# A change to a kernel

A Trainium2 kernel in raw Bass. Each change is traced through the code before it is run; then its result is given, and at the end why.

## The inputs

From the reference program:

~~~python
kernel_name = 'mk_sandwich_d2_jaxref_r8_be8f3e'
~~~

The reference program's inputs, by name, type and shape:

~~~text
L0_attn_x: float32 [4, 1024, 128]
L0_attn_Wqkv: float32 [384, 128]
L0_attn_Wout: float32 [128, 128]
L0_ffn_w_ln1: float32 [128]
L0_ffn_Wq: float32 [128, 1024]
L0_ffn_Wkva: float32 [128, 48]
L0_ffn_Wkvb: float32 [16, 512]
L0_ffn_Wo: float32 [1024, 128]
L0_ffn_w_ln2: float32 [128]
L0_ffn_Wgate: float32 [128, 8]
L0_ffn_expert_bias: float32 [8]
L0_ffn_Wg: float32 [8, 128, 64]
L0_ffn_Wu: float32 [8, 128, 64]
L0_ffn_Wd: float32 [8, 64, 128]
L0_ffn_sWg: float32 [1, 128, 64]
L0_ffn_sWu: float32 [1, 128, 64]
L0_ffn_sWd: float32 [1, 64, 128]
L1_attn_w_qkv: float32 [128, 384]
L1_ffn_U1: float32 [128, 32]
L1_ffn_V1: float32 [32, 512]
L1_ffn_b1: float32 [512]
L1_ffn_U2: float32 [512, 32]
L1_ffn_V2: float32 [32, 128]
L1_ffn_b2: float32 [128]
~~~

## The kernel

This version passes the check below. Parts that the changes do not touch are left out, as marked.

~~~python
from contextlib import ExitStack
import concourse.bass as bass
from concourse import mybir
import numpy as np
P = 128
F32 = mybir.dt.float32
BF16 = mybir.dt.bfloat16
ALU = mybir.AluOpType
ACT = mybir.ActivationFunctionType
AX_X = mybir.AxisListType.X
BATCH, T, C = 4, 1024, 128
TOK = BATCH * T
TILES = TOK // P
CH = 512
CT = CH // P
HALVES = T // CH
KB = T // P
HEADS, QUAD = 16, 4
NQ = HEADS // QUAD
ITEMS = BATCH * NQ
UNIT = CH
ROWS_P = (KB * (KB + 1) // 2) * P // UNIT
UNITS = ROWS_P * QUAD
VW = 32
EPS = 1e-5
BASE = 1
NEG = -1e30
QTERM = (0, 0, 0, 1, 1, 2)
KTERM = (0, 1, 2, 0, 1, 0)
LAT, ROPE, MD = 16, 32, 48
EXPERTS, TOPK, INNER = 8, 2, 64
PAIRS = EXPERTS // 2
# ... lines 33 to 35 left out
    units = []
    for g in range(ROWS_P):
        segs = []
        for off, (k, q) in enumerate(blocks[4 * g:4 * g + 4]):
# ... lines 40 to 43 left out
        units.append([tuple(s) for s in segs])
# ... lines 45 to 48 left out
    units = []
    for g in range(ROWS_P):
        segs = []
        for off, (q, k) in enumerate(blocks[4 * g:4 * g + 4]):
# ... lines 53 to 56 left out
        units.append([tuple(s) for s in segs])
    return units
S_UNITS = key_major_units()
M_UNITS = query_major_units()
def build(nc, ins, consts, out):
    stack = ExitStack()
    with stack:
# ... lines 64 to 66 left out
        def sem(name):
            phase_sems.append(nc.alloc_semaphore(name=name))
            nc.sync.sem_inc(phase_sems[-1], BASE)
            return phase_sems[-1]
# ... lines 71 to 76 left out
        def wait_alone(eng, semaphore, value, *others):
            pairs = [(x, v + BASE if isinstance(v, int) else eng.to_reg(v + BASE))
                     for x, v in ((semaphore, value), *others)]
            eng.wait_ge(semaphore, BASE + 1)
            for x, v in pairs:
                eng.wait_ge(x, v)
        q8_d = scratch("q8_d", [ITEMS, 2, 3, 8, 2, T], BF16)
        k8_d = scratch("k8_d", [ITEMS, 2, 3, 8, 2, T], BF16)
        v8_d = scratch("v8_d", [TOK, HEADS * VW])
        qm_d = scratch("qm_d", [ITEMS, 3, MD, QUAD, T], BF16)
        vm_d = scratch("vm_d", [TOK, VW])
        mx_d = scratch("mx_d", [ITEMS, 3, QUAD, T], BF16)
        o_d = scratch("o_d", [ITEMS, P, T])
# ... lines 90 to 94 left out
        zero_f = sb("zero_f", [P, P])
# ... lines 96 to 101 left out
        ps = stack.enter_context(nc.psum_tensor("ps", [P, 8, UNIT], F32))
        pmax = sb("pmax", [P, QUAD, KB, 2])
        mx_sb = sb("mx_sb", [P, 2, QUAD * KB])
        MR = QUAD * KB
        mx_turned = sb("mx_turned", [P, MR])
        m_parts = sb("m_parts", [P, 2, 3, MR], BF16)
        m_rest = sb("m_rest", [P, MR])
        o_sb = sb("o_sb", [P, 1, T])
        kterm_d = [scratch(f"kterm{c}_d", [BATCH, 2 * MD, T], BF16) for c in range(3)]
        NB = 4
        q_buf = sb("q_buf", [P, NB, 3 * QUAD * T], BF16)
        k_buf = sb("k_buf", [P, NB, 3 * T], BF16)
        v_buf = sb("v_buf", [P, NB, KB * QUAD * VW])
# ... lines 115 to 139 left out
            def _(sp):
                sp.dma_start(x_res[:, :, :], ins["x"].rearrange("b (t p) c -> p (b t) c", p=P)).then_inc(ld_w, 16)
                for n, w in w_sb.items():
                    sp.dma_start(w[tuple(slice(None) for _ in w.shape)], consts[n]).then_inc(ld_w, 16)
                sp.wait_ge(ld_w, 16 * (1 + len(w_sb)) + BASE)
# ... lines 145 to 172 left out
            def _(dve):
                dve.wait_ge(fold_mm, 1 + BASE)
                for half in range(2):
                    for qd in range(2):
                        nc.vector.tensor_copy(
                            wabs[:, half, qd, :, :],
                            ps[:, 0, (half * 8 + qd * 4) * LAT:(half * 8 + qd * 4 + 4) * LAT]
                            .rearrange("p (h r) -> p r h", h=QUAD))
                dve.wait_ge(fold_mm, 2 + BASE)
                nc.vector.tensor_copy(wout_m[:, 0, :], ps[:, 1, 0:C])
                nc.vector.tensor_copy(wout_m[:, 1, :], ps[:, 2, 0:C])
# ... lines 184 to 251 left out
        def run_chunks(eng, body, front=(), rest=None):
# ... lines 253 to 306 left out
                def _(pool):
                    with pool.Fori(0, BATCH) as b:
                        for u in range(2):
                            norm.inverse(pool, b, u)
                        for u in range(2):
                            for s in range(2):
                                pool.wait_ge(s_p2, 4 * b + 2 * u + s + 1 + BASE)
                                nc.gpsimd.tensor_tensor(parts[:, u, s, 2, :], rest[:, u, s, :], parts[:, u, s, 1, :],
                                                        ALU.subtract).then_inc(s_p3, 1)
# ... lines 316 to 368 left out
        def attention(name, scale, latent, has_max, clip):
            S_BANKS, M_BANKS = (4, 2) if has_max else (6, 0)
# ... lines 371 to 383 left out
            s_s = sem(nm + "_s")
            s_e = sem(nm + "_e")
            s_clip = sem(nm + "_clip")
            s_sel = sem(nm + "_sel")
            s_pv = sem(nm + "_pv")
            s_oc = sem(nm + "_oc")
            s_ost = sem(nm + "_ost")
            s_m = sem(nm + "_m")
            s_mr = sem(nm + "_mr")
            s_pm = sem(nm + "_pm")
            s_mT = sem(nm + "_mT")
            s_m1 = sem(nm + "_m1")
            s_m2 = sem(nm + "_m2")
            s_m3 = sem(nm + "_m3")
            s_m4 = sem(nm + "_m4")
            s_mst = sem(nm + "_mst")
            s_one = sem(nm + "_one")
            s_oneld = [sem(nm + f"_oneld{h}") for h in range(2)]
            s_pi = sem(nm + "_pi")
# ... lines 403 to 416 left out
            def slot(i, off=0):
                return (i + off) % NB
            def uses(b, i, off=0):
                return b + (i + off) // NB + 1
            def run_items(eng, item, first=None, rest=None):
                if first is not None:
                    first()
                item(0, 0, 0)
                with eng.Fori(0, BATCH - 1) as b:
                    for i in range(1, NQ + 1):
                        item(b, i, None)
                for i in range(1, NQ):
                    item(BATCH - 1, i, (BATCH - 1) * NQ + i)
                if rest is not None:
                    rest()
            def count_of(eng, b, i):
                if isinstance(b, int):
                    return b * NQ + i
                count = eng.alloc_register()
                eng.reg_mov(count, b * NQ + i)
                return eng.snap(count, donate=True, min_val=i, max_val=(BATCH - 2) * NQ + i)
            with nc.Block() as block:
                @block.sync
                def _(sp):
# ... lines 441 to 518 left out
                    def item(b, i, last):
                        n = b * NQ + i
                        if last is None or last + 2 < ITEMS:
                            sp.wait_ge(s_s, UNITS * n + BASE)
                            load(b, i, 2)
                        if last != 0:
                            store(n - 1)
                        if has_max and (last is None or last + 1 < ITEMS):
                            maxima(b, i, 1)
                    def store(n):
                        sp.wait_ge(s_oc, n + 1 + BASE)
                        sp.dma_start(o_d[bass.ds(n, 1), :, :].rearrange("n p t -> (n p) t"), o_sb[:, 0, :])\
                            .then_inc(s_ost, 16)
# ... lines 532 to 534 left out
                def _(pe):
                    def score_unit(n, i, t):
                        g, j = divmod(t, QUAD)
                        bank = s_bank0 + t % S_BANKS
                        s = slot(i)
                        pe.wait_ge(s_e, UNITS * n + t + 1 + BASE)
                        for k, q0, nq, off in S_UNITS[g]:
                            o = ps[:, bank, off * P:(off + nq) * P]
                            if latent:
                                for c in range(3):
                                    mm = nc.tensor.matmul(o, ks[0:97, s, c, k * P:(k + 1) * P],
                                                          qs[0:97, s, c, j, q0 * P:(q0 + nq) * P],
                                                          start=(c == 0), stop=(c == 2))
                            else:
                                mm = nc.tensor.matmul(o, qs[:, s, 1, j // 2, k * P:(k + 1) * P],
# ... lines 550 to 552 left out
                    def max_unit(m, b, i, off, k):
# ... lines 554 to 559 left out
                        bank = m_bank0 + k % M_BANKS
                        for q, k0, nk, o_, _ in M_UNITS[g]:
                            o = ps[:, bank, o_ * P:(o_ + nk) * P]
                            has_diag = k0 + nk - 1 == q
                            if latent:
                                mm = nc.tensor.matmul(o, qs[0:96, s, 0, j, q * P:(q + 1) * P],
                                                      ks[0:96, s, 0, k0 * P:(k0 + nk) * P],
                                                      start=True, stop=not has_diag, skip_group_check=True)
                            else:
                                mm = nc.tensor.matmul(o, qs[:, s, 0, j, q * P:(q + 1) * P],
                                                      qs[:, s, 1, j // 2, k0 * P:(k0 + nk) * P],
                                                      start=True, stop=not has_diag, skip_group_check=True)
                            if has_diag:
                                mm = nc.tensor.matmul(ps[:, bank, (o_ + nk - 1) * P:(o_ + nk) * P],
                                                      ident_bf[:, :], causal_bf[:, :], start=False, stop=True,
                                                      skip_group_check=True)
                        mm.then_inc(s_m, 1)
                    def value_row(n, i, g):
# ... lines 578 to 584 left out
                        for k, q0, nq, off in S_UNITS[g]:
                            for bank, lo, hi in ((0, 0, 4), (1, 4, 8)):
# ... lines 587 to 589 left out
                                for j in range(QUAD):
                                    v = vs[:, s, k, 0:VW] if latent else vs[:, s, k, j * VW:(j + 1) * VW]
                                    mm = nc.tensor.matmul(
# ... lines 593 to 595 left out
                                        skip_group_check=True)
                        mm.then_inc(s_pv, 1)
                    def first():
# ... lines 599 to 610 left out
                    def item(b, i, last):
# ... lines 612 to 627 left out
                def _(act):
                    def item(b, i, last):
                        n = b * NQ + i
                        for t in range(UNITS):
                            g, j = divmod(t, QUAD)
                            act.wait_ge(s_s, UNITS * n + t + 1 + BASE)
                            if j == 0:
                                act.wait_ge(s_pv, ROWS_P * n + g + 1 + BASE)
                            nc.scalar.activation(pr_buf[:, (g % PRING) * QUAD + j, :],
                                                 ps[:, s_bank0 + t % S_BANKS, :], ACT.Exp, scale=scale)\
                                .then_inc(s_e, 1)
                    run_items(act, item, lambda: act.sem_inc(s_e, S_BANKS))
                @block.gpsimd
                def _(pool):
                    def item(b, i, last):
                        n = b * NQ + i
                        for t in range(UNITS):
                            g, j = divmod(t, QUAD)
                            for k, q0, nq, off in diag[g]:
                                if clip:
                                    wait_alone(pool, s_clip, UNITS * n + t + 1)
                                else:
                                    wait_alone(pool, s_e, UNITS * n + t + 1 + S_BANKS)
                                blk = pr_buf[:, (g % PRING) * QUAD + j, off * P:(off + 1) * P]
                                nc.gpsimd.affine_select(out=blk, in_=blk, compare_op=ALU.is_ge, fill=0.0, base=0,
                                                        pattern=[[1, P]], channel_multiplier=-1).then_inc(s_sel, 1)
                    if has_max and not latent:
                        nc.gpsimd.memset(minus_one, -1.0).then_inc(s_one, 1)
# ... lines 656 to 659 left out
                def _(dve):
                    def reduce_unit(m, i, off, k):
                        j, g = divmod(k, ROWS_P)
                        n = m + off
                        dve.wait_ge(s_m, UNITS * n + k + 1 + BASE)
                        if k == 0:
                            dve.wait_ge(s_pm, n + BASE)
                        bank = m_bank0 + k % M_BANKS
# ... lines 668 to 670 left out
                        r.then_inc(s_mr, 1)
                        if k == UNITS - 1:
                            dve.wait_ge(s_mr, UNITS * (n + 1) + M_BANKS + BASE)
                            if not (isinstance(n, int) and n == 0):
                                dve.wait_ge(s_mT, n + BASE)
                            nc.vector.tensor_reduce(mx_sb[:, (i + off) % 2, :],
                                                    pmax[:, :, :, :].rearrange("p j q a -> p (j q) a"),
                                                    AX_X, ALU.max).then_inc(s_pm, 1)
                    def split_maxima(m, i, off):
                        n = m + off
                        mp = m_parts[:, (i + off) % 2, :, :]
                        dve.wait_ge(s_pm, n + 1 + BASE)
                        dve.wait_ge(s_m4, n + BASE)
                        nc.vector.transpose(mx_turned[:, :], mx_sb[:, (i + off) % 2, :]).then_inc(s_mT, 1)
                        dve.wait_ge(s_mT, n + 1 + BASE)
                        dve.wait_ge(s_mst, 16 * (P // MR) * n + BASE)
                        nc.vector.tensor_copy(mp[:, 0, :], mx_turned[:, :]).then_inc(s_m1, 1)
                        dve.wait_ge(s_m1, n + 1 + BASE)
                        nc.vector.tensor_tensor(m_rest[:, :], mx_turned[:, :], mp[:, 0, :], ALU.subtract)\
                            .then_inc(s_m2, 1)
                        dve.wait_ge(s_m2, n + 1 + BASE)
                        nc.vector.tensor_copy(mp[:, 1, :], m_rest[:, :]).then_inc(s_m3, 1)
                        dve.wait_ge(s_m3, n + 1 + BASE)
                        nc.vector.tensor_tensor(mp[:, 2, :], m_rest[:, :], mp[:, 1, :], ALU.subtract)\
                            .then_inc(s_m4, 1)
                    def first():
                        if not latent:
                            clear(dve, (0, 1), s_clear[0])
                        if has_max:
                            dve.sem_inc(s_mr, M_BANKS)
                            nc.vector.memset(pmax[:, :, :, :], -3.0e38).then_inc(s_pi, 1)
                            if latent:
                                nc.vector.memset(ks[96:97, :, :, :], -1.0).then_inc(s_one, 1)
                            dve.wait_ge(s_pi, 1 + BASE)
                            for k in range(UNITS):
                                reduce_unit(0, 0, 0, k)
                            split_maxima(0, 0, 0)
                            for k in range(LEAD):
                                reduce_unit(0, 0, 1, k)
                    def copy_outputs(n):
                        dve.wait_ge(s_pv, ROWS_P * (n + 1) + PRING + BASE)
                        dve.wait_ge(s_ost, 16 * n + BASE)
                        nc.vector.tensor_copy(o_sb[:, 0, :].rearrange("p (a t) -> p a t", a=2),
                                              ps[:, o_bank:o_bank + 2, :]).then_inc(s_oc, 1)
                    def item(b, i, last):
                        n = count_of(dve, b, i)
                        for t in range(UNITS):
                            g, j = divmod(t, QUAD)
                            if clip:
                                dve.wait_ge(s_e, UNITS * n + t + 1 + S_BANKS + BASE)
                                p = pr_buf[:, (g % PRING) * QUAD + j, :]
                                nc.vector.tensor_scalar(p, p, float(np.exp(-10.0)), float(np.exp(10.0)),
                                                        ALU.max, ALU.min).then_inc(s_clip, 1)
                            if has_max:
                                for off, k in m_events(t, last):
                                    reduce_unit(n, i, off, k)
                                if t == UNITS - LEAD + 1 and (last is None or last + 1 < ITEMS):
                                    split_maxima(n, i, 1)
# ... lines 729 to 734 stand in the diff
            oT = work(2, NQ, CH)
            rden = work(2, CT, HEADS)
            on = work(2, CT, C)
            onT = work(2, CH)
            y = work(2, CT, C)
            s_ld = [sem(f"{name}_ld{u}") for u in range(2)]
            s_T = sem(name + "_T")
            s_rd = sem(name + "_rd")
            s_on = sem(name + "_on")
            s_T2 = sem(name + "_T2")
            s_c2 = sem(name + "_c2")
            s_y = sem(name + "_y")
            s_yc = sem(name + "_yc")
            s_res = sem(name + "_res")
            banks = (0, 1, 6, 7)
            with nc.Block() as block:
                @block.sync
                def _(sp):
                    def load(b, u, ahead):
                        sp.wait_ge(s_T, 8 * b + 4 * u + 1 + BASE)
                        sp.dma_start(oT[:, u, :, :],
                                     o_d[bass.ds(b * NQ, NQ), :, u * CH:(u + 1) * CH]
                                     .rearrange("n p t -> p n t")).then_inc(s_ld[u], 16)
                    run_chunks(sp, load)
                @block.tensor
                def _(pe):
                    pe.sem_inc(s_T, CT + 1)
                    if wo is not None:
                        pe.sem_inc(s_T2, 2)
                    def turn_outputs(b, u):
                        pe.wait_ge(s_ld[u], 16 * (b + 1) + BASE)
# ... lines 766 to 787 left out
                def _(act):
                    def body(b, u, ahead):
                        act.wait_ge(s_T2, 2 * b + u + 3 + BASE)
                        act.wait_ge(s_y, 2 * b + BASE)
                        nc.scalar.activation(onT[:, u, :], ps[:, 2 + u, :], ACT.Copy).then_inc(s_c2, 1)
                        act.wait_ge(s_y, 2 * b + u + 1 + BASE)
                        act.wait_ge(s_res, 2 * b + u + 1 + BASE)
                        nc.scalar.activation(y[:, u, :, :].rearrange("p a b -> p (a b)"), ps[:, 4 + u, :],
                                             ACT.Copy).then_inc(s_yc, 1)
                    if wo is not None:
                        run_chunks(act, body)
                @block.gpsimd
                def _(pool):
                    run_chunks(pool, lambda b, u, ahead: norm.inverse(pool, b, u))
                @block.vector
                def _(dve):
                    dve.sem_inc(s_on, CT)
                    dve.sem_inc(s_res, 2)
# ... lines 806 to 836 left out
                    def add(b, u):
# ... lines 838 to 843 left out
        def project_latent():
# ... lines 845 to 850 left out
            JOBS = 7
# ... lines 852 to 854 left out
            rest = work(JOBS, CH)
# ... lines 856 to 880 left out
            def behind(u, j, d):
                at = u * JOBS + j - d
# ... lines 883 to 886 left out
            with nc.Block() as block:
                @block.vector
                def _(dve):
# ... lines 890 to 900 left out
                    def third_part(b, u, j):
                        n, r, rows, rot = job(b, u, j)
# ... lines 903 to 905 left out
                    def jobs(b, u, ahead):
# ... lines 907 to 911 left out
                        for j in range(JOBS):
                            n, r, rows, rot = job(b, u, j)
# ... lines 914 to 934 left out
                def _(pool):
# ... lines 936 to 938 left out
                    def first_rest(b, u, j):
                        n, r, rows, rot = job(b, u, j)
# ... lines 941 to 1083 left out
                def _(sp):
                    def load(b, u, ahead):
                        sp.wait_ge(s_T, 8 * b + 4 * u + 1 + BASE)
                        sp.dma_start(oT[:, u, :, :],
                                     o_d[bass.ds(b * NQ, NQ), :, u * CH:(u + 1) * CH]
                                     .rearrange("n p t -> p n t")).then_inc(s_ld[u], 16)
                        sp.wait_ge(s_x2, 2 * b + u + 1 + BASE)
                        sp.dma_start(xx[:, u, :, :],
                                     xx_d[bass.ds(b * T + u * CH, CH), :].rearrange("(t p) c -> p t c", p=P))\
                            .then_inc(s_xx[u], 16)
                    run_chunks(sp, load)
# ... lines 1095 to 1126 left out
                def _(act):
                    def body(b, u, ahead):
                        for half in range(2):
                            act.wait_ge(s_T2, 4 * b + 2 * u + half + 4 + BASE)
                            act.wait_ge(s_y, 2 * b + BASE)
                            nc.scalar.activation(onT[:, u, half, :], ps[:, 2 + 2 * u + half, :], ACT.Copy)\
                                .then_inc(s_c2, 1)
                    run_chunks(act, body)
# ... lines 1135 to 1158 left out
        def experts():
# ... lines 1160 to 1163 left out
            GP = PAIRS + 1
# ... lines 1165 to 1198 left out
            with nc.Block() as block:
# ... lines 1200 to 1240 left out
                def _(pool):
                    pool.sem_inc(rms.s_go, 1)
                    def front(b):
                        for u in range(2):
                            rms.inverse(pool, b, u)
                    def body(b, following):
                        if following is not None:
                            front(following)
                        for u in range(2):
                            norm.inverse(pool, b, u)
                    run_sequences(pool, body, front)
                @block.tensor
                def _(pe):
# ... lines 1254 to 1278 left out
                    def body(b, following):
# ... lines 1280 to 1296 left out
                        for u in range(2):
# ... lines 1298 to 1300 left out
                            for t in range(CT):
                                for j in range(GP):
                                    rows = P if j < PAIRS else INNER
# ... lines 1304 to 1311 left out
                def _(dve):
                    dve.sem_inc(s_h, 2)
                    def gate(b, u):
# ... lines 1315 to 1319 left out
                        pr = prob[:, u, :, :]
# ... lines 1321 to 1358 left out
                    def body(b, following):
                        for u in range(2):
                            dve.wait_ge(s_z, 2 * b + BASE)
                            for j in range(GP):
                                n = 2 * GP * b + GP * u + j
                                rows = P if j < PAIRS else INNER
# ... lines 1365 to 1389 left out
        def low_rank_ffn():
# ... lines 1391 to 1412 left out
            with nc.Block() as block:
                @block.vector
                def _(dve):
# ... lines 1416 to 1423 left out
                    def body(b, u, ahead):
# ... lines 1425 to 1436 left out
                        nc.vector.tensor_tensor(tiles_of(x_res, b, u), tiles_of(x_res, b, u), y[:, u, :, :],
                                                ALU.add).then_inc(s_res, 1)
                    run_chunks(dve, body, (front, lambda b, u: front(0, 1)))
                @block.gpsimd
                def _(pool):
                    def body(b, u, ahead):
                        if not isinstance(b, int):
                            norm.inverse(pool, b + 1, u)
                        norm2.inverse(pool, b, u)
                    run_chunks(pool, body, (lambda b, u: norm.inverse(pool, 0, 0),
                                            lambda b, u: norm.inverse(pool, 0, 1)))
                @block.tensor
                def _(pe):
                    pe.sem_inc(s_h, FB + 1)
                    pe.sem_inc(s_y, 2)
# ... lines 1452 to 1479 left out
                def _(act):
                    act.sem_inc(s_gl, FB)
                    def copy_turned(b, u):
                        act.wait_ge(s_T, 2 * b + u + 1 + BASE)
                        act.wait_ge(s_h, FB * (2 * b + u) + 1 + BASE)
                        nc.scalar.activation(xnT[:, u, :], ps[:, u, :], ACT.Copy).then_inc(s_xT, 1)
                    def body(b, u, ahead):
                        act.wait_ge(s_y, 2 * b + u + 1 + BASE)
                        for f in range(FB):
                            act.wait_ge(s_h, FB * (2 * b + u + 1) + f + 2 + BASE)
                            nc.scalar.activation(hT[:, u, f, :], ps[:, h_bank0 + f, :], ACT.Gelu_apprx_tanh,
                                                 bias=w_sb["b1"][:, f:f + 1]).then_inc(s_gl, 1)
                        if ahead is not None:
                            copy_turned(*ahead)
                    run_chunks(act, body, (copy_turned,))
                @block.sync
                def _(sp):
                    def body(b, u, ahead):
                        sp.wait_ge(s_res, 2 * b + u + 1 + BASE)
                        sp.dma_start(out.rearrange("b (t p) c -> p (b t) c", p=P)
                                     [:, bass.ds((b * HALVES + u) * CT, CT), :],
                                     tiles_of(x_res, b, u)).then_inc(s_st[u], 16)
                    run_chunks(sp, body)
                    for u in range(2):
                        sp.wait_ge(s_st[u], 16 * BATCH + BASE)
# ... lines 1505 to 1511 stand in the diff
        project_latent()
        end_phase()
        attention("am", 0.125, latent=True, has_max=True, clip=False)
        end_phase()
        finish_latent()
        end_phase()
        experts()
# ... lines 1519 to 1525 stand in the diff
        low_rank_ffn()
        end_phase()
def lay_out(inputs):
    a = {k: np.asarray(v) for k, v in inputs.items()}
    f = np.float32
    order = np.arange(C).reshape(NQ, 2, 2, 8).transpose(0, 2, 3, 1).reshape(-1)
    w0, w1 = a["L0_attn_Wqkv"].T, a["L1_attn_w_qkv"]
    c = {
        "wq0": w0[:, 0:C][:, order], "wk0": w0[:, C:2 * C][:, order], "wv0": w0[:, 2 * C:],
        "wq1": w1[:, 0:C][:, order], "wk1": w1[:, C:2 * C][:, order], "wv1": w1[:, 2 * C:],
        "wout0": a["L0_attn_Wout"].T,
    }
    wq = a["L0_ffn_Wq"].reshape(C, HEADS, 64)
    c["wq_nope"] = wq[:, :, 0:32].transpose(2, 1, 0)
    rope = wq[:, :, 32:].reshape(C, NQ, QUAD, 32).transpose(0, 1, 3, 2)
    swap = np.arange(32).reshape(16, 2)[:, ::-1].reshape(-1)
    c["wq_rope"] = rope.reshape(C, NQ, P)
    c["wq_rope_sw"] = rope[:, :, swap].reshape(C, NQ, P)
    c["wkva"] = a["L0_ffn_Wkva"]
    c["wkva_sw"] = np.concatenate([a["L0_ffn_Wkva"][:, 0:LAT], a["L0_ffn_Wkva"][:, LAT + swap]], axis=1)
    wkvb = a["L0_ffn_Wkvb"].reshape(LAT, HEADS, 32)
    z = np.zeros((32, HEADS, P), f)
    for h in range(HEADS):
        z[:, h, (h % 8) * LAT:(h % 8 + 1) * LAT] = wkvb[:, h].T
# ... lines 1550 to 1554 left out
    c["bias"] = np.broadcast_to(a["L0_ffn_expert_bias"], (P, EXPERTS))
# ... lines 1556 to 1586 left out
~~~

## The check

Each version is built for the chip and then run in the instruction-level simulator with its race detector on. The run must end, and the outputs must be finite and agree with the reference within bounds. A version can fail by a data race, a semaphore race, a deadlock, NaN or inf, wrong values, a read of memory that it has not written, or a refusal by the build. The simulator fills memory that was never written with NaN and refuses most reads of bytes that still belong to an earlier tile.

## Change 1, to the kernel above

~~~diff
--- before.py
+++ after.py
@@ -729,6 +729,353 @@
                             if t == QUAD - 1 and last != 0:
                                 copy_outputs(n - 1)
                     run_items(dve, item, first, lambda: copy_outputs(ITEMS - 1))
+        def attention8(name, scale, has_max, clip):
+            PAIRS_I = 2 * ROWS_P
+            NSB = 2 if has_max else 3
+            LEAD = 3
+            PLAG, PRING = 2, 4
+            assert NQ % PRING == 0
+            o_bank, s_bank0, m_bank0, M_BANKS = 0, 2, 6, 2
+            DIMS = 48
+            KROWS = DIMS + 3 if has_max else DIMS
+            n_loads = 2 * (6 + 3) + 1
+            qs = q_buf[:, :, 0:2 * T].rearrange("p n (a t) -> p n a t", a=2)
+            ks = q_buf[:, :, 2 * T:4 * T].rearrange("p n (a t) -> p n a t", a=2)
+            vs = v_buf[:, :, :].rearrange("p n (k w) -> p n k w", k=KB)
+            spare = k_buf[:, :, :].rearrange("p n t -> p (n t)").bitcast(F32)
+            o_two = spare[:, 0:2 * T].rearrange("p (a t) -> p a t", a=2)
+            mask_f = spare[:, 2 * T:2 * T + CH]
+            junk = spare[:, 2 * T + CH:2 * T + 2 * CH]
+            minus_one = spare[0:3, 2 * T + 2 * CH:2 * T + 4 * CH].bitcast(BF16)[:, 0:2 * T]
+            ring = q_buf[:, 0:2, 4 * T:12 * T].bitcast(F32).rearrange("p n (u t) -> p n u t", t=UNIT)
+            def units(i, g, j, cnt=1):
+                at = ((ROWS_P * i + g) % PRING) * QUAD + j
+                return ring[:, at // 8, at % 8:at % 8 + cnt, :]
+            nm = name
+            s_ld = [sem(f"{nm}_ld{s}") for s in range(NB)]
+            s_mrow = [sem(f"{nm}_mrow{s}") for s in range(NB)]
+            s_s = sem(nm + "_s")
+            s_e = sem(nm + "_e")
+            s_clip = sem(nm + "_clip")
+            s_sel = sem(nm + "_sel")
+            s_pv = sem(nm + "_pv")
+            s_oc = sem(nm + "_oc")
+            s_ost = sem(nm + "_ost")
+            s_m = sem(nm + "_m")
+            s_mr = sem(nm + "_mr")
+            s_pm = sem(nm + "_pm")
+            s_mT = sem(nm + "_mT")
+            s_m1 = sem(nm + "_m1")
+            s_m2 = sem(nm + "_m2")
+            s_m3 = sem(nm + "_m3")
+            s_m4 = sem(nm + "_m4")
+            s_mst = sem(nm + "_mst")
+            s_one = sem(nm + "_one")
+            s_oneld = sem(nm + "_oneld")
+            s_pi = sem(nm + "_pi")
+            diag = [[s for s in unit if s[0] == s[1]] for unit in S_UNITS]
+            diags_before = [sum(2 * len(d) for d in diag[:g]) for g in range(ROWS_P + 1)]
+            DIAGS = diags_before[-1]
+            def slot(i, off=0):
+                return (i + off) % NB
+            def uses(b, i, off=0):
+                return b + (i + off) // NB + 1
+            def run_items(eng, item, first=None, rest=None):
+                if first is not None:
+                    first()
+                item(0, 0, 0)
+                with eng.Fori(0, BATCH - 1) as b:
+                    for i in range(1, NQ + 1):
+                        item(b, i, None)
+                for i in range(1, NQ):
+                    item(BATCH - 1, i, (BATCH - 1) * NQ + i)
+                if rest is not None:
+                    rest()
+            def count_of(eng, b, i):
+                if isinstance(b, int):
+                    return b * NQ + i
+                count = eng.alloc_register()
+                eng.reg_mov(count, b * NQ + i)
+                return eng.snap(count, donate=True, min_val=i, max_val=(BATCH - 2) * NQ + i)
+            def max_row(g, last):
+                off, r = divmod(g + LEAD, ROWS_P)
+                if last is not None and last + 1 + off >= ITEMS:
+                    return None
+                return 1 + off, r
+            with nc.Block() as block:
+                @block.sync
+                def _(sp):
+                    def load(b, i, off):
+                        s = slot(i, off)
+                        n = b * NQ + i + off
+                        seq = b + (i + off) // NQ
+                        quad = (i + off) % NQ
+                        for pr in range(2):
+                            for t in range(6):
+                                sp.dma_start(qs[64 * pr + 8 * t:64 * pr + 8 * t + 8, s, :, :],
+                                             q8_d[bass.ds(n, 1), pr, QTERM[t], :, :, :]
+                                             .rearrange("n d h t -> (n d) h t")).then_inc(s_ld[s], 16)
+                            for t0, cnt in ((0, 3), (3, 2), (5, 1)):
+                                sp.dma_start(
+                                    ks[64 * pr + 8 * t0:64 * pr + 8 * (t0 + cnt), s, :, :],
+                                    k8_d[bass.ds(n, 1), pr, 0:cnt, :, :, :]
+                                    .rearrange("n c d h t -> (n c d) h t")).then_inc(s_ld[s], 16)
+                        sp.dma_start(vs[:, s, :, :],
+                                     v8_d[bass.ds(seq * T, T), quad * QUAD * VW:(quad + 1) * QUAD * VW]
+                                     .rearrange("(k p) w -> p k w", p=P)).then_inc(s_ld[s], 16)
+                    def maxima(b, i, off):
+                        n = b * NQ + i + off
+                        s = slot(i, off)
+                        sp.wait_ge(s_m4, n + 1 + BASE)
+                        for a in range(P // MR):
+                            sp.dma_start(mx_d[bass.ds(n, 1), :, :, :]
+                                         .rearrange("n c h (k a q) -> a (n h k) c q", a=P // MR, q=MR)[a],
+                                         m_parts[MR * a:MR * (a + 1), (i + off) % 2, :, :]).then_inc(s_mst, 16)
+                        sp.wait_ge(s_mst, 16 * (P // MR) * (n + 1) + BASE)
+                        for pr in range(2):
+                            sp.dma_start(qs[64 * pr + DIMS:64 * pr + KROWS, s, :, :],
+                                         mx_d[bass.ds(n, 1), :, :, :]
+                                         .rearrange("n c (a r) t -> (n c) a r t", r=2)[:, :, pr, :])\
+                                .then_inc(s_mrow[s], 16)
+                    def first():
+                        sp.sem_inc(s_ost, 16)
+                        load(0, 0, 0)
+                        load(0, 0, 1)
+                        if has_max:
+                            sp.wait_ge(s_one, 1 + BASE)
+                            for s in range(NB):
+                                for pr in range(2):
+                                    sp.dma_start(ks[64 * pr + DIMS:64 * pr + KROWS, s, :, :],
+                                                 minus_one.rearrange("p (a t) -> p a t", a=2))\
+                                        .then_inc(s_oneld, 16)
+                            maxima(0, 0, 0)
+                    def item(b, i, last):
+                        n = b * NQ + i
+                        if last is None or last + 2 < ITEMS:
+                            sp.wait_ge(s_s, PAIRS_I * n + BASE)
+                            load(b, i, 2)
+                        if last != 0:
+                            store(n - 1, (i + 1) % 2)
+                        if has_max and (last is None or last + 1 < ITEMS):
+                            maxima(b, i, 1)
+                    def store(n, half):
+                        sp.wait_ge(s_oc, n + 1 + BASE)
+                        sp.dma_start(o_d[bass.ds(n, 1), :, :].rearrange("n p t -> (n p) t"), o_two[:, half, :])\
+                            .then_inc(s_ost, 16)
+                    run_items(sp, item, first, lambda: store(ITEMS - 1, 1))
+                    sp.wait_ge(s_ost, 16 * (ITEMS + 1) + BASE)
+                @block.tensor
+                def _(pe):
+                    def score_pair(n, i, g, p):
+                        t = 2 * g + p
+                        bank = s_bank0 + 2 * (t % NSB)
+                        s = slot(i)
+                        wait_alone(pe, s_e, PAIRS_I * n + t + 1)
+                        for k, q0, nq, off in S_UNITS[g]:
+                            for pr in range(2):
+                                rows = slice(64 * pr, 64 * pr + KROWS)
+                                mm = nc.tensor.matmul(ps[:, bank + pr, off * P:(off + nq) * P],
+                                                      ks[rows, s, p, k * P:(k + 1) * P],
+                                                      qs[rows, s, p, q0 * P:(q0 + nq) * P],
+                                                      start=True, stop=True)
+                        mm.then_inc(s_s, 1)
+                    def max_unit(m, b, i, off, g, j):
+                        n = m + off
+                        s = slot(i, off)
+                        p, pr = divmod(j, 2)
+                        rows = slice(64 * pr, 64 * pr + DIMS)
+                        if g == 0 and j == 0:
+                            pe.wait_ge(s_ld[s], 16 * n_loads * uses(b, i, off) + BASE)
+                        wait_alone(pe, s_mr, UNITS * n + QUAD * g + j + 1)
+                        for q, k0, nk, o_, _ in M_UNITS[g]:
+                            mm = nc.tensor.matmul(ps[:, m_bank0 + j % M_BANKS, o_ * P:(o_ + nk) * P],
+                                                  qs[rows, s, p, q * P:(q + 1) * P],
+                                                  ks[rows, s, p, k0 * P:(k0 + nk) * P],
+                                                  start=True, stop=True)
+                        mm.then_inc(s_m, 1)
+                    def value_row(n, i, g, part=None):
+                        s = slot(i)
+                        if part != 1:
+                            if clip:
+                                pe.wait_ge(s_clip, PAIRS_I * n + 2 * (g + 1) + BASE)
+                            else:
+                                pe.wait_ge(s_e, PAIRS_I * n + 2 * (g + 1) + NSB + BASE)
+                            pe.wait_ge(s_sel, DIAGS * n + diags_before[g + 1] + BASE)
+                            if g == 0:
+                                pe.wait_ge(s_oc, n + BASE)
+                        for k, q0, nq, off in S_UNITS[g]:
+                            for bank, lo, hi in ((0, 0, 4), (1, 4, 8)):
+                                a, z = max(q0, lo), min(q0 + nq, hi)
+                                if a >= z:
+                                    continue
+                                for j in range(QUAD):
+                                    mm = nc.tensor.matmul(
+                                        ps[VW * j:VW * (j + 1), o_bank + bank, (a - lo) * P:(z - lo) * P],
+                                        vs[:, s, k, j * VW:(j + 1) * VW],
+                                        units(i, g, j)[:, 0, (off + a - q0) * P:(off + z - q0) * P],
+                                        start=(k == 0), stop=(k == hi - 1), tile_position=(0, VW * j),
+                                        skip_group_check=True)
+                        mm.then_inc(s_pv, 1)
+                    def max_units(n, b, i, off, g, which):
+                        for j in which:
+                            max_unit(n, b, i, off, g, j)
+                    def first():
+                        pe.sem_inc(s_pv, PRING)
+                        if has_max:
+                            for g in range(ROWS_P):
+                                max_units(0, 0, 0, 0, g, range(QUAD))
+                            for g in range(LEAD):
+                                max_units(0, 0, 0, 1, g, range(QUAD))
+                            pe.wait_ge(s_oneld, 16 * 2 * NB + BASE)
+                    def item(b, i, last):
+                        s = slot(i)
+                        n = count_of(pe, b, i)
+                        if has_max:
+                            pe.wait_ge(s_mrow[s], 16 * 2 * uses(b, i) + BASE)
+                        pe.wait_ge(s_ld[s], 16 * n_loads * uses(b, i) + BASE)
+                        for g in range(ROWS_P):
+                            ahead = max_row(g, last) if has_max else None
+                            score_pair(n, i, g, 0)
+                            if ahead is not None:
+                                max_units(n, b, i, *ahead, (0, 1))
+                            score_pair(n, i, g, 1)
+                            if g >= PLAG:
+                                value_row(n, i, g - PLAG)
+                            elif last != 0:
+                                value_row(n - 1, i - 1, g - PLAG + ROWS_P)
+                            if ahead is not None:
+                                max_units(n, b, i, *ahead, (2, 3))
+                    def rest():
+                        for g in range(ROWS_P - PLAG, ROWS_P):
+                            value_row(ITEMS - 1, ITEMS - 1, g)
+                    run_items(pe, item, first, rest)
+                @block.scalar
+                def _(act):
+                    def copy_outputs(n, half):
+                        act.wait_ge(s_pv, ROWS_P * (n + 1) + PRING + BASE)
+                        act.wait_ge(s_ost, 16 * n + BASE)
+                        nc.scalar.activation(o_two[:, half, :].rearrange("p (a t) -> p a t", a=2),
+                                             ps[:, o_bank:o_bank + 2, :], ACT.Copy).then_inc(s_oc, 1)
+                    def item(b, i, last):
+                        n = b * NQ + i
+                        for g in range(ROWS_P):
+                            for p in range(2):
+                                t = 2 * g + p
+                                bank = s_bank0 + 2 * (t % NSB)
+                                act.wait_ge(s_s, PAIRS_I * n + t + 1 + BASE)
+                                if p == 0:
+                                    act.wait_ge(s_pv, ROWS_P * n + g + 1 + BASE)
+                                nc.scalar.activation(units(i, g, 2 * p, 2), ps[:, bank:bank + 2, :],
+                                                     ACT.Exp, scale=scale).then_inc(s_e, 1)
+                                if has_max and g == PLAG and p == 0 and last != 0:
+                                    copy_outputs(n - 1, (i + 1) % 2)
+                    def first():
+                        act.sem_inc(s_e, NSB)
+                    run_items(act, item, first, (lambda: copy_outputs(ITEMS - 1, 1)) if has_max else None)
+                @block.gpsimd
+                def _(pool):
+                    def split_maxima(n, half):
+                        mp = m_parts[:, half, :, :]
+                        wait_alone(pool, s_mT, n + 1, (s_mst, 16 * (P // MR) * n))
+                        nc.gpsimd.tensor_copy(mp[:, 0, :], mx_turned[:, :]).then_inc(s_m1, 1)
+                        wait_alone(pool, s_m1, n + 1)
+                        nc.gpsimd.tensor_tensor(m_rest[:, :], mx_turned[:, :], mp[:, 0, :], ALU.subtract)\
+                            .then_inc(s_m2, 1)
+                        wait_alone(pool, s_m2, n + 1)
+                        nc.gpsimd.tensor_copy(mp[:, 1, :], m_rest[:, :]).then_inc(s_m3, 1)
+                        wait_alone(pool, s_m3, n + 1)
+                        nc.gpsimd.tensor_tensor(mp[:, 2, :], m_rest[:, :], mp[:, 1, :], ALU.subtract)\
+                            .then_inc(s_m4, 1)
+                    def item(b, i, last):
+                        n = b * NQ + i
+                        for g in range(ROWS_P):
+                            for p in range(2):
+                                for k, q0, nq, off in diag[g]:
+                                    if clip:
+                                        wait_alone(pool, s_clip, PAIRS_I * n + 2 * g + p + 1)
+                                    else:
+                                        wait_alone(pool, s_e, PAIRS_I * n + 2 * g + p + 1 + NSB)
+                                    blk = units(i, g, 2 * p, 2)[:, :, off * P:(off + 1) * P]
+                                    nc.gpsimd.affine_select(out=blk, in_=blk, compare_op=ALU.is_ge, fill=0.0, base=0,
+                                                            pattern=[[0, 2], [1, P]], channel_multiplier=-1)\
+                                        .then_inc(s_sel, 1)
+                            if has_max and g == ROWS_P - LEAD and (last is None or last + 1 < ITEMS):
+                                split_maxima(n + 1, (i + 1) % 2)
+                    def first():
+                        if has_max:
+                            nc.gpsimd.memset(minus_one, -1.0).then_inc(s_one, 1)
+                            nc.gpsimd.memset(mask_f[:, 0:CH - P], 0.0).then_inc(s_one, 1)
+                            nc.gpsimd.tensor_copy(mask_f[:, CH - P:], zero_f[:, :]).then_inc(s_one, 1)
+                            split_maxima(0, 0)
+                    run_items(pool, item, first)
+                @block.vector
+                def _(dve):
+                    def reduce_unit(m, i, off, g, j):
+                        n = m + off
+                        if g == 0 and j == 0:
+                            wait_alone(dve, s_m, UNITS * n + 1, (s_pm, n))
+                        else:
+                            wait_alone(dve, s_m, UNITS * n + QUAD * g + j + 1)
+                        bank = m_bank0 + j % M_BANKS
+                        for q, k0, nk, o_, part in M_UNITS[g]:
+                            sc = ps[:, bank, o_ * P:(o_ + nk) * P]
+                            mx = pmax[:, j, q, part:part + 1]
+                            if k0 + nk - 1 == q:
+                                r = nc.vector.tensor_tensor_reduce(
+                                    out=junk[:, 0:nk * P], in0=sc, in1=mask_f[:, (4 - nk) * P:], scale=1.0,
+                                    scalar=-3.0e38, op0=ALU.add, op1=ALU.max, accum_out=mx)
+                            else:
+                                r = nc.vector.tensor_reduce(mx, sc, AX_X, ALU.max)
+                        r.then_inc(s_mr, 1)
+                    def gather_maxima(m, i, off):
+                        n = m + off
+                        dve.wait_ge(s_mr, UNITS * (n + 1) + M_BANKS + BASE)
+                        if not (isinstance(n, int) and n == 0):
+                            dve.wait_ge(s_mT, n + BASE)
+                        nc.vector.tensor_reduce(mx_sb[:, (i + off) % 2, :],
+                                                pmax[:, :, :, :].rearrange("p j q a -> p (j q) a"),
+                                                AX_X, ALU.max).then_inc(s_pm, 1)
+                        dve.wait_ge(s_pm, n + 1 + BASE)
+                        dve.wait_ge(s_m4, n + BASE)
+                        nc.vector.transpose(mx_turned[:, :], mx_sb[:, (i + off) % 2, :]).then_inc(s_mT, 1)
+                    def first():
+                        if has_max:
+                            dve.sem_inc(s_mr, M_BANKS)
+                            nc.vector.memset(pmax[:, :, :, :], -3.0e38).then_inc(s_pi, 1)
+                            dve.wait_ge(s_pi, 1 + BASE)
+                            dve.wait_ge(s_one, 3 + BASE)
+                            for g in range(ROWS_P):
+                                for j in range(QUAD):
+                                    reduce_unit(0, 0, 0, g, j)
+                            gather_maxima(0, 0, 0)
+                            for g in range(LEAD):
+                                for j in range(QUAD):
+                                    reduce_unit(0, 0, 1, g, j)
+                    def copy_outputs(n, half):
+                        dve.wait_ge(s_pv, ROWS_P * (n + 1) + PRING + BASE)
+                        dve.wait_ge(s_ost, 16 * n + BASE)
+                        nc.vector.tensor_copy(o_two[:, half, :].rearrange("p (a t) -> p a t", a=2),
+                                              ps[:, o_bank:o_bank + 2, :]).then_inc(s_oc, 1)
+                    def item(b, i, last):
+                        n = count_of(dve, b, i)
+                        for g in range(ROWS_P):
+                            ahead = max_row(g, last) if has_max else None
+                            if clip:
+                                for p in range(2):
+                                    two = units(i, g, 2 * p, 2)
+                                    dve.wait_ge(s_e, PAIRS_I * n + 2 * g + p + 1 + NSB + BASE)
+                                    nc.vector.tensor_scalar(two, two,
+                                                            float(np.exp(-10.0)), float(np.exp(10.0)),
+                                                            ALU.max, ALU.min).then_inc(s_clip, 1)
+                                    if g == PLAG and p == 0 and last != 0:
+                                        copy_outputs(n - 1, (i + 1) % 2)
+                            if ahead is not None:
+                                off, r = ahead
+                                for j in range(QUAD):
+                                    reduce_unit(n, i, off, r, j)
+                                if r == ROWS_P - 1:
+                                    gather_maxima(n, i, off)
+                    run_items(dve, item, first, (lambda: copy_outputs(ITEMS - 1, 1)) if clip else None)
         def finish_heads8(name, wo):
             area_at[0] = 0
             norm = Norm(name + "ln")
@@ -1505,7 +1852,7 @@
         end_phase()
         project_heads8("p0", w_sb["wq0"][:, :], w_sb["wk0"][:, :], w_sb["wv0"][:, :])
         end_phase()
-        attention("a0", 8.0 ** -0.5, latent=False, has_max=False, clip=True)
+        attention8("a0", 8.0 ** -0.5, has_max=False, clip=True)
         end_phase()
         finish_heads8("f0", w_sb["wout0"][:, :])
         end_phase()
@@ -1519,7 +1866,7 @@
         end_phase()
         project_heads8("p1", w_sb["wq1"][:, :], w_sb["wk1"][:, :], w_sb["wv1"][:, :])
         end_phase()
-        attention("a1", 8.0 ** -0.5, latent=False, has_max=True, clip=False)
+        attention8("a1", 8.0 ** -0.5, has_max=True, clip=False)
         end_phase()
         finish_heads8("f1", None)
         end_phase()
~~~

### Trace

1. The diff, hunk by hunk.
 - Hunk 1 adds `attention8`. `q_buf` now holds Q, K and the exp ring. `k_buf` becomes `spare` (`o_two`, `mask_f`, `junk`, `minus_one`). PSUM: outputs in banks 0-1, score pairs from bank 2, maxima in banks 6-7. It creates new semaphores, among them a single `s_ost` and a single `s_oneld`. Maxima are split on gpsimd; in a1 the scalar engine copies the outputs.
 - Hunk 2 switches a0 to `attention8` with clip and without max.
 - Hunk 3 switches a1 to `attention8` with max and without clip.

2. Constants. ROWS_P = 36*128/512 = 9, UNITS = 36, PAIRS_I = 18, ITEMS = 16, NQ = 4, MR = 32.

3. Do the views fit? One `q_buf` slot has 12288 bf16: Q takes 0:2048, K 2048:4096, and slots 0-1 carry the ring in 4096:12288, which is 4096 fp32 or 8 units each. That gives 16 units = PRING*QUAD. `at % 8` is even for pairs, so a pair never crosses a slot. `spare` has 6144 fp32 per partition: `o_two` 0:2048, `mask_f` 2048:2560, `junk` 2560:3072, `minus_one` 3072:4096 (2048 bf16). Nothing overlaps.

4. Does the operand layout match? Q terms fill rows 0:48 with six groups of 8. K groups (0,3), (3,2), (5,1) give terms 0,1,2,0,1,0, which is `KTERM`. The weight order `(NQ,2,2,8).transpose(0,2,3,1)` puts head 2a+r at pr = r, h = a, which agrees with `divmod(j, 2)`. The maxima use `(a r)` the same way. Rows 48:51 hold -1 on the K side and the three maxima parts on the Q side. These close.

5. Ring and score banks. Row R = 9n+g uses R mod 4. The code uses 9i+g, and 36b is a multiple of 4, so they agree. Exp waits `s_pv` >= 9n+g+1 above BASE, with 4 preset, so value row R-4 is finished. 18 mod 3 = 0 and 18 mod 2 = 0, so the pair banks rotate evenly. With `s_e` preset to NSB, score t waits for exp t-NSB. For a0 the pairs are banks 2-3, 4-5, 6-7; for a1 they are 2-3 and 4-5, clear of 6-7.

6. Could two row tiles share a bank? Scores with pr = 0 use rows from 0 and bank `bank`; pr = 1 uses rows from 64 and `bank + 1`. Maxima have pr = j%2, equal to the bank parity. The Trainium skill's PSUM page warns about different row tiles in one bank and quadrant; here they differ in bank. In the value rows, k = 0 covers q 0..3 in g = 0 and q 4..7 in g = 1, so each output bank gets one start per quadrant.

7. Loads. Item n loads n+2 after `s_s` reaches 18n+BASE. The slot's last user is n-2, whose last value rows 7 and 8 precede the later scores of item n-1 on the in-order TensorE. `s_ld` is one semaphore per slot, 19 DMAs a use, waited for in full. With LEAD = 3, g = 6 of item n starts maxima of n+2, whose slot that load fills. The last legal case is guarded by `last + 1 + off >= ITEMS`.

8. Does a1 deadlock on the copy? At g = 2 the scalar engine issues exp t = 4, then waits for all rows of n-1. PE issues rows 7 and 8 of n-1 at g = 0 and 1, before `value_row(n, 0)` waits on `s_oc` >= n. The copy is therefore reachable. Item n+1's maxima finish at g = 5, gpsimd splits them at g = 6, and sync feeds `s_mrow` before the next item. No cycle.

9. Maxima. `mask_f[:, (4-nk)*P:]` has nk*P columns and ends on the diagonal block. What `zero_f` holds is set in left-out lines. If it is plain zero, the maximum covers extra keys of one block, and subtracting a larger row constant cancels in the softmax unless it underflows. `s_one` is waited at 1 by sync for the first memset and at 3 by vector for the mask. `s_oneld` is waited for in full (128). One input is in PSUM, one in SBUF, legal on VectorE.

10. Is `junk` ordered? In g = 0 the segments of q = 0 and q = 1 are both diagonal, so two `tensor_tensor_reduce` write `junk[:, 0:...]` back to back, with no semaphore wait between them. Nobody reads `junk`. The Trainium skill says that a next VectorE op normally starts after the pipe empties, but that this is no visibility fence for a read after a write; for two writes it does not say. This remains a possible finding, confined to a1.

11. Output stores. `o_sb` is replaced by two halves. The lines are `act.wait_ge(s_ost, 16 * n + BASE)` (vector in a0), `sp.sem_inc(s_ost, 16)`, and `.then_inc(s_ost, 16)` on every store. For copy m the target above BASE is 16m = preset 16 + 16(m-1), meant as "stores 0..m-2 have landed", since the half was last read by store m-2.
 - Copy 0: target 0. Copy 1: target 16, met by the preset. Both halves are fresh.
 - Copy 2: writes half 0, target 32, intended as preset + store 0.
 - Copy 7: target 112, intended as preset + stores 0..5. Copy 15: target 240, stores 0..13.

12. Can a later store contribute to that count? Sync issues store 1 after `sp.wait_ge(s_oc, n + 1 + BASE)` with n = 1, that is, after copy 1. Copy 2 runs one item later, so store 1 is already issued or in flight when copy 2 waits for 32. Between store 0 and store 1 sync waits only on `s_s`, `s_oc` and, with max, `s_m4` and `s_mst`. In a0 none of these says store 0 has landed, and no wait on `s_ost` stands on sync before the very end. So 32 can be assembled as 16 + x from store 0 + (16-x) from store 1.

13. Does the queue order close it? Both stores are on the sync queue. The Trainium skill's DMA page says completion is not FIFO per issuing engine, and that two DMAs in flight on one semaphore can satisfy a threshold before the earlier has landed; it asks for one semaphore per in-flight slot. The old kernel had one buffer: its copy n waited for `16 * n`. Whether it too had a preset is in left-out lines. Every other multi-slot stream shown (`s_ld[s]`, `s_mrow[s]`, `s_ld[u]`, `s_st[u]`) has a semaphore per slot. `s_ost` does not, and nothing closes this question in a0.

14. `s_mst`: four DMAs share it, but sync waits for all 64(n+1) before the next four start. It closes, unlike `s_ost`.

15. Weighing. The layout, ring, bank and progress checks close. The `s_ost` wait can be met by increments of two unordered stores, on every item from the third on, and it is met in a0, ahead of anything in a1. The `junk` overwrites in a1 come later and are less certain. The consequence of the first is also an overwrite of a half still being read, but the ambiguous wait itself is the nearer failure. The forecast is a semaphore race on `a0_ost`.

Verdict before the run: it fails with a semaphore race (chance of passing: 30 in 100).

### Result

The version failed with a semaphore race.

~~~text
SemaphoreRace: DVE (I-4179) waits for semaphore $114 a0_ost >= 33, which can be met by SP (I-755) (incremented it to 33) and also by SP (I-819) (incremented it to 49): on hardware the wait may pass after either.
~~~

## Trying a fix

Steps 11 to 13 found this fault. The DVE wait for 33 is copy 2's target of 32 plus BASE; I-755 (to 33) is store 0 and I-819 (to 49) is store 1. Each half of `o_two` needs its own semaphore, in a0 and a1.

~~~diff
--- before.py
+++ after.py
@@ -761,5 +761,5 @@
             s_pv = sem(nm + "_pv")
             s_oc = sem(nm + "_oc")
-            s_ost = sem(nm + "_ost")
+            s_ost = [sem(nm + f"_ost{h}") for h in range(2)]
             s_m = sem(nm + "_m")
             s_mr = sem(nm + "_mr")
@@ -839,5 +839,4 @@
                                 .then_inc(s_mrow[s], 16)
                     def first():
-                        sp.sem_inc(s_ost, 16)
                         load(0, 0, 0)
                         load(0, 0, 1)
@@ -862,7 +861,8 @@
                         sp.wait_ge(s_oc, n + 1 + BASE)
                         sp.dma_start(o_d[bass.ds(n, 1), :, :].rearrange("n p t -> (n p) t"), o_two[:, half, :])\
-                            .then_inc(s_ost, 16)
+                            .then_inc(s_ost[half], 16)
                     run_items(sp, item, first, lambda: store(ITEMS - 1, 1))
-                    sp.wait_ge(s_ost, 16 * (ITEMS + 1) + BASE)
+                    for half in range(2):
+                        sp.wait_ge(s_ost[half], 16 * (ITEMS // 2) + BASE)
                 @block.tensor
                 def _(pe):
@@ -954,5 +954,5 @@
                     def copy_outputs(n, half):
                         act.wait_ge(s_pv, ROWS_P * (n + 1) + PRING + BASE)
-                        act.wait_ge(s_ost, 16 * n + BASE)
+                        act.wait_ge(s_ost[half], 8 * (n - half) + BASE)
                         nc.scalar.activation(o_two[:, half, :].rearrange("p (a t) -> p a t", a=2),
                                              ps[:, o_bank:o_bank + 2, :], ACT.Copy).then_inc(s_oc, 1)
@@ -1054,5 +1054,5 @@
                     def copy_outputs(n, half):
                         dve.wait_ge(s_pv, ROWS_P * (n + 1) + PRING + BASE)
-                        dve.wait_ge(s_ost, 16 * n + BASE)
+                        dve.wait_ge(s_ost[half], 8 * (n - half) + BASE)
                         nc.vector.tensor_copy(o_two[:, half, :].rearrange("p (a t) -> p a t", a=2),
                                               ps[:, o_bank:o_bank + 2, :]).then_inc(s_oc, 1)
~~~

Copy n uses half n mod 2, so 8 * (n - half) counts the earlier stores of that half: 16 for copies 2 and 3, 112 for copy 15. The next store on that semaphore follows the copy through `s_oc`, so no second store can meet the wait. The preset goes, and the final waits ask for 128 on each half. One semaphore per phase is added. The back-to-back `junk` writes in a1 remain the main risk of a hidden fault. Chance of passing: 70 in 100.

The patched version failed with a data race.

~~~text
RaceCondition: Single-core race (core 0)
WRITE(k_buf) without proper synchronization with prior op WRITE(k_buf) which is DVE instruction #2244, but this WRITE is only synchronized with DVE instructions through #2243.
Prior Instruction I-21736 : DVE TENSOR_TENSOR_REDUCE_ADD_MAX wait:S[a1_m]>=6 out=[dt.float32@k_buf_set+2560:[[6144, 128], [1, 512]], dt.float32@pmax_set+15:[[64, 128], [1, 1]]] in=[dt.float32@ps_set+3072:[[4096, 128], [1, 512]], dt.float32@k_buf_set+2048:[[6144, 128], [1, 512]], -300000000000000000000000000000000000000, 1] isa_opcode=174 verify=True op_name=TENSOR_TENSOR_REDUCE_ADD_MAX rd1_en=True subdim=0 shape=CustomDveShape.TTSS imm2=0.0 row=1 perf_max=0 stateful=False 
[cut]
~~~

### A second try, on top of the first

The race on `a0_ost` no longer shows; a fault it hid does. The message, cut after I-21736, reports two unordered writes of `k_buf`. Offset 2560 is `junk` (2 * T + CH). I-21736 waits for `a1_m` >= 6, which is row 1, j = 0, unit 4 counted from 0. The next writer, likely unit 5, waits for the next `s_m` count; PE let that matmul start after unit 3's `s_mr`, as M_BANKS is 2. That leaves unit 4, DVE #2244, uncovered. Step 10 suspected `junk`, but only within one unit. The change's single `junk` sets this off. A repair needs one area per maxima bank, since unit k follows unit k-2, and separate columns per segment within a unit; `o_` already separates those.

~~~diff
--- before.py
+++ after.py
@@ -746,6 +746,6 @@
             o_two = spare[:, 0:2 * T].rearrange("p (a t) -> p a t", a=2)
             mask_f = spare[:, 2 * T:2 * T + CH]
-            junk = spare[:, 2 * T + CH:2 * T + 2 * CH]
-            minus_one = spare[0:3, 2 * T + 2 * CH:2 * T + 4 * CH].bitcast(BF16)[:, 0:2 * T]
+            junk = spare[:, 2 * T + CH:2 * T + 3 * CH].rearrange("p (a t) -> p a t", a=M_BANKS)
+            minus_one = spare[0:3, 2 * T + 3 * CH:2 * T + 5 * CH].bitcast(BF16)[:, 0:2 * T]
             ring = q_buf[:, 0:2, 4 * T:12 * T].bitcast(F32).rearrange("p n (u t) -> p n u t", t=UNIT)
             def units(i, g, j, cnt=1):
@@ -1023,5 +1023,6 @@
                             if k0 + nk - 1 == q:
                                 r = nc.vector.tensor_tensor_reduce(
-                                    out=junk[:, 0:nk * P], in0=sc, in1=mask_f[:, (4 - nk) * P:], scale=1.0,
+                                    out=junk[:, bank - m_bank0, o_ * P:(o_ + nk) * P], in0=sc,
+                                    in1=mask_f[:, (4 - nk) * P:], scale=1.0,
                                     scalar=-3.0e38, op0=ALU.add, op1=ALU.max, accum_out=mx)
                             else:
~~~

Units k and k+1 now write different areas, and unit k+2 is ordered behind unit k through `s_mr`, PE and `s_m`; segments of one unit have disjoint columns. UNITS is 36, even, so the parity holds across items. `minus_one` moves to 3584:4608 of 6144 fp32, clear of the rest. What stays open is the part of a1 not yet reached: the mask built from `zero_f`, and the maxima split on gpsimd. Chance of passing: 77 in 100.

The patched version passed the check.

The run confirms the patched version in the simulator; it was not run on a chip. Both patches cure their faults and give up no overlap; they cost 512 more fp32 columns of `spare` and one more semaphore in each of a0 and a1. "A repair needs one area per maxima bank" is too strong: a wait on `s_mr` before the next unit's `junk` write would also serve. "Each half of `o_two` needs its own semaphore" is too strong as well: sync could wait for the earlier stores to land before it issues the next, though two stores could then never overlap. The mask was not in "the part of a1 not yet reached": I-21736 already reads it, at offset 2048 of `k_buf`; only its effect on the values was open. No run tested the per-segment columns or the move of `minus_one` alone.

## Why change 1 failed

For `s_ost`, the message's rule decides. An increment that the wait did not count is safe if ordered after the wait or after the increments it counted; store 1's is ordered after neither. By the DMA page that step 13 cites, a chip could be harmed: copy 2 could overwrite half 0 while store 0 still reads it (not run).

The old kernel had one `o_sb`, and its copy n waited for `16 * n + BASE`. Unless left-out lines preset `s_ost`, that is every earlier store, so no two were in flight.

The second fault has another rule: the race detector wants two VectorE writes of the same bytes ordered by a wait or an explicit drain, and program order on VectorE is not enough for it. The bank handshake orders a unit only behind the one two before it, so scratch shared by neighbouring units is unordered. No printed line reads `junk`, so as far as the printed lines show its contents reach no output: the second patch answers the race detector, and nothing printed shows an output that a chip would get wrong without it.

The trace in hindsight. The forecast was right, with the right cause. Steps 11 to 13 decided it.

Step 12 is false in "so store 1 is already issued or in flight when copy 2 waits": in a0 nothing makes copy 2 wait for that issue, so store 1 only may be in flight, which is enough for the race. In a1 it holds: TensorE waits on `s_mrow` for item 3 before the last value rows of item 2, and sync issues those `s_mrow` DMAs after store 1.

Step 10's doubt about `junk` was borne out in part by the run of the first fix: the race is between writes of two units, the earlier one in g = 1, and not within one unit of g = 0. Its claim that q = 0 and q = 1 stand in g = 0 rests on a left-out order and is likely false: the reported write, in row 1, is four blocks wide and ends on the diagonal of q = 7, so row 0 likely holds the first four blocks of q = 7.

Step 13 is false in "Every other multi-slot stream shown": the stores of the two halves of `m_parts` share `s_mst`, which is safe for the reason in step 14, not through a semaphore per slot.

Step 9 rests on the left-out filling of `zero_f`, and step 13 leaves the old preset to left-out lines. The passing run of the patched version bears on the ring, bank and progress checks in the simulator only.

To carry over. When a single output buffer becomes two alternating halves, check whether a store of the other half can be in flight at the copy's wait. If it can, and its increment is ordered after neither the wait nor the increments that the wait counts, a wait on a shared DMA semaphore that does not count it no longer says which store has landed, so give each half its own, or issue the next store only after the counted ones have landed. Check scratch outputs that nobody reads as well: for the race detector, two writes of the same bytes need an order there too, or bytes of their own.
